# A change to a kernel

A Trainium2 kernel in raw Bass. Each change is traced through the code before it is run; then its result is given, and at the end why.

## The inputs

From the reference program:

~~~python
kernel_name = 'mk_xattn_ffn_d1_seqx_r4_b2c291'
~~~

The reference program's inputs, by name, type and shape:

~~~text
x: float32 [32, 128, 256]
ctx_1024: float32 [32, 128, 256]
itok_BxS_8_8191: int32 [32, 128]
itok_BxS2_1_8191: int32 [32, 128]
mask_BxSxS2_if1: int32 [32, 128, 128]
L0_xattn_W_q: float32 [256, 256]
L0_xattn_W_k: float32 [256, 256]
L0_xattn_W_v: float32 [256, 256]
L0_xattn_W_o: float32 [256, 256]
L0_ffn_W_exp: float32 [256, 1024]
L0_ffn_b_exp: float32 [1024]
L0_ffn_up_weights: float32 [10, 512, 2, 2]
L0_ffn_up_bias: float32 [1024]
L0_ffn_down_weights: float32 [10, 512, 2, 2]
L0_ffn_W_con: float32 [1024, 256]
L0_ffn_b_con: float32 [256]
L0_ffn_down_bias: float32 [256]
~~~

## The kernel

This version passes the check below. Parts that the changes do not touch are left out, as marked.

~~~python
from collections import namedtuple
from functools import partial
from contextlib import ExitStack
import concourse.bass as bass
from concourse import mybir
ALU = mybir.AluOpType
ACT = mybir.ActivationFunctionType
AX_X = mybir.AxisListType.X
F32 = mybir.dt.float32
F32R = mybir.dt.float32r
BF16 = mybir.dt.bfloat16
I32 = mybir.dt.int32
P = 128
BATCHES = 32
DM = 256
KD = DM // P
HEADS, HD = 16, 16
HID = 1024
HC = HID // P
GB = 4
G = BATCHES // GB
GT = GB * P
BLOCK_STAGES = 7
MIX_STAGES = 3
PARTS = 3
# ... lines 26 to 35 left out
FACTOR_AT = [HC * (2 ** (k + 1) - 2) for k in range(BLOCK_STAGES)]
FACTOR_N = HC * (2 ** (BLOCK_STAGES + 1) - 2)
MIX_UP = [(k, blk * 2 * s + sub, blk * 2 * s + sub + s, blk * s + sub)
          for k, s in enumerate((1, 2, 4)) for blk in range(HC // (2 * s)) for sub in range(s)]
MIX_DOWN = [x for k in (2, 1, 0) for x in MIX_UP if x[0] == k]
def build(nc, x, ctx_t, masks, pos, slopes, w_attn, w_exp_t, w_con, up_bias, out_bias,
          up_factors, down_factors, up_mix, down_mix, ones, out):
    part_scr = nc.dram_tensor("part_scr", (2, 2, PARTS, DM, GT), BF16).ap()
    pos_scr = nc.dram_tensor("pos_scr", (2, PARTS, P, GT), BF16).ap()
    max_scr = nc.dram_tensor("max_scr", (GB, PARTS * HEADS, P), BF16).ap()
    with ExitStack() as stack:
        def sb(name, shape, dt=F32):
            return stack.enter_context(nc.sbuf_tensor(name, shape, dt))
        def sem(name):
            return stack.enter_context(nc.semaphore(name))
        def region(name, *lives):
            tensors, size = [], 0
            for n, life in enumerate(lives):
                words = 0
                with ExitStack() as at_start:
                    for m, (shape, dt) in enumerate(life):
                        tensors.append(at_start.enter_context(nc.sbuf_tensor(f"{name}_{n}_{m}", [P, *shape], dt)))
                        count = 1
                        for d in shape:
                            count *= d
                        words += count // 2 if dt == BF16 else count
                size = max(size, words)
            sb(name, [P, size])
            return tensors
        ident = sb("ident", [P, P])
        ident_bf = sb("ident_bf", [P, P], BF16)
        x_all = sb("x_all", [P, BATCHES, DM])
        hid_bias = sb("hid_bias", [P, HC])
        upb = sb("upb", [P, HC])
        bias_sum = sb("bias_sum", [P, DM])
        mixw = [sb(f"mixw{d}", [P, MIX_STAGES, HC // 2, 4]) for d in range(2)]
# ... lines 72 to 76 left out
        row_least = sb("row_least", [P, 1])
        row_masked = sb("row_masked", [P, 1])
        masked = sb("masked", [P, GB], I32)
        mask_squares = x_all[:, BATCHES // 2:, :].rearrange("p b n -> p (b n)")
        all_masks = mask_squares.bitcast(I32)
        w_oh = sb("w_oh", [P, KD, DM], F32R)
        w_ol = sb("w_ol", [P, KD, DM], F32R)
# ... lines 84 to 89 left out
        ah = sb("ah", [P, KD, GT], F32R)
# ... lines 91 to 93 left out
        recip = sb("recip", [P, 2, HEADS])
        attn = sb("attn", [P, GB, DM])
        values_1 = sb("values1", [P, GB, HEADS, VW])
        mix_tmp = sb("mix_tmp", [P, MIX_TMP, DM + 1])
# ... lines 98 to 107 stand in the diff
        stack_ = ((HEADS, GT), BF16)
        (q_stack_0, k_stack_0, values_0, w2h, w2l, gh, gl) = region(
            "attend_mem", [stack_, stack_, ((GB, HEADS, VW), F32)],
            [*[((HC, DM), F32R)] * 2, *[((HID_BUFS, GT), F32R)] * 2])
        (q_stack_1, k_stack_1, wa, posi, posf, posr, posp, slope, outb, gf, x_res, y_out) = region(
            "odd_stack_mem", [stack_, stack_],
            [((4, KD, DM), F32), ((2, GT), I32), ((2, GT), F32), ((2, GT), F32), ((2, PARTS, GT), BF16), ((2,), F32),
             ((2, DM), F32)],
            [((HID_BUFS, GT), F32), *[((GB, DM), F32)] * 2])
# ... lines 117 to 119 left out
        psum = stack.enter_context(nc.psum_tensor("psum", [P, 8, 512], F32))
        wa_in = [sem(f"wa_in{w}") for w in range(4)]
        pos_in = sem("pos_in")
        all_masks_in, squares_done, least_found, rows_found, masked_full, masked_ready = (
            sem(n) for n in ("all_masks_in", "squares_done", "least_found", "rows_found", "masked_full", "masked_ready"))
# ... lines 125 to 137 left out
        pos_val, pos_hi, pos_rest, pos_mid, pos_split = (sem(f"pos_{n}") for n in ("val", "hi", "rest", "mid", "split"))
        pos_stored = sem("pos_stored")
# ... lines 140 to 153 left out
        pair_full = [sem(f"pair_full{c}") for c in range(2)]
        pair_free = [sem(f"pair_free{c}") for c in range(2)]
        turn_full = sem("turn_full")
        turn_free = sem("turn_free")
        pv_full = sem("pv_full")
        pv_free = sem("pv_free")
# ... lines 160 to 167 stand in the diff
            sem(n) for n in ("m_over", "m_zero", "m_safe", "m_hi", "m_rest", "m_mid", "m_split"))
        max_stored = [sem(f"max_stored{b}") for b in range(GB)]
        max_in = [sem(f"max_in{b}") for b in range(GB)]
        den_done = sem("den_done")
# ... lines 172 to 183 left out
        FIRST_STEP, LOOP_STEP, LOOP_TURNS, LAST_STEP = -2, 1, 2, G
        BUTTERFLIES = {G - 2: "down mixes", G - 1: "up mixes", G: "products"}
        def stages(step):
            return [g if 0 <= g < G else None for g in (step, step - 1, step + 2, step + 1)]
        SCORE_T = [("exp", 1, 2 * GB), ("max", 0, 0), ("turn_x", 2, 1), ("query", 2, 1)]
        SCORE = [("max", 0, 2 * GB), ("value", 3, 1), ("output", 1, 1)]
        PAIR = [("key", 3, 1), ("attn", 1, 1)]
# ... lines 191 to 200 left out
        pair_table = counts(PAIR)
# ... lines 202 to 208 left out
        def at(table, name, g):
            value = table[name, g.start]
            if isinstance(g.turn, int) and g.turn == 0 and isinstance(g.n, int):
                return value
            by = table[name, g.start + 2] - value
            return value + by * g.turn
# ... lines 215 to 219 left out
        def wait(eng, s, value):
            if not (isinstance(value, int) and value <= 0):
                eng.wait_ge(s, value)
        def wait_apart(eng, s, value):
            if isinstance(value, int):
                wait(eng, s, value)
            else:
                eng.wait_ge(s, value)
                eng.sem_inc(waits_passed, 1)
# ... lines 229 to 233 left out
        def pipeline(eng, step, begin=0):
            for j in range(begin, LOOP_STEP):
                step(None, *groups(j))
            with eng.Fori(0, LOOP_TURNS) as turn:
# ... lines 238 to 241 left out
        def norm_stats(g, batches):
            xg = x_all[:, bass.ds(GB * g, GB), :]
            for b in batches:
                last = nc.vector.bn_stats(stats[:, b, :], xg[:, b, :])
                if b == GB - 1:
                    last.then_inc(stats_done, 1)
# ... lines 248 to 252 left out
        def norm_apply(dve, g, n, batches=range(GB)):
            xg = x_all[:, bass.ds(GB * g, GB), :]
            if batches[0] == 0:
                dve.wait_ge(rstd_done, n + 1)
            for b in batches:
                last = nc.vector.tensor_scalar(xn[:, b, :], xg[:, b, :], mean_var[:, b, 0:1], rstd[:, b:b + 1],
                                               ALU.subtract, ALU.mult)
                if b == GB - 1:
                    last.then_inc(xn_done, 1)
        def norm_rstd(pool, n):
            wait_apart(pool, var_done, n + 1)
            nc.gpsimd.tensor_scalar(var_eps[:, :], mean_var[:, :, 1], EPS, None, ALU.add).then_inc(eps_done, 1)
            wait_apart(pool, eps_done, n + 1)
            nc.gpsimd.tensor_tensor(rstd[:, :], var_eps[:, :], neg_half[:, :], ALU.pow).then_inc(rstd_done, 1)
        def mixes():
            for d, (bufs, plan) in ((1, ([mix_spare[:, :, 0:DM], down_a], MIX_DOWN)), (0, ([mix_spare, wet], MIX_UP))):
# ... lines 269 to 271 left out
                    wa0, wb0, wa1, wb1 = (0, 1, 2, 3) if d == 0 else (0, 2, 1, 3)
                    yield src, dst, a, b, a, w[:, wa0:wa0 + 1], w[:, wb0:wb0 + 1]
                    yield src, dst, a, b, b, w[:, wa1:wa1 + 1], w[:, wb1:wb1 + 1]
        all_mixes = list(enumerate(mixes()))
# ... lines 276 to 283 stand in the diff
        def mix_source_ready(eng, n):
# ... lines 285 to 291 stand in the diff
                eng.wait_ge(mix_out, n)
        last_block = (BLOCK_STAGES - 1) % 2
        SLOT = [psum[:, 0:2, :], psum[:, 2:4, :]]
        PV, TURN = psum[:, 4, :], psum[:, 5, :]
        PAIR_BANK = [psum[:, 6, :], psum[:, 7, :]]
# ... lines 297 to 300 left out
        made_pieces += [tuple(w[:, c:c + HC // 2, :].rearrange(flat) for w in (w2h, w2l)) for c in (0, HC // 2)]
        def use(s, name, g):
            return at(slot_table[s], name, g)
        def max_use(g, i):
            return (i % 2, use(i % 2, "max", g) + i // 2) if g.start == 0 else (1, use(1, "max", g) + i)
        def bank_is_full(eng, s, name, g, c):
            if c == 0:
                eng.wait_ge(half_full[s], at(half_table[s], name, g) + 1)
            else:
                eng.wait_ge(slot_full[s], use(s, name, g) + 1)
        def round_of(g):
            return g.start // 2 + g.turn
        with nc.Block() as block:
            @block.sync
            def _(sp):
# ... lines 316 to 318 left out
                def load_ctx(g):
                    sp.dma_start(ctx_raw[:], ctx_t[bass.ds(g, 1)].rearrange("g p k n -> p (g k) n"))\
                        .then_inc(ctx_in, 16)
                def store_parts(g, pieces):
                    for n in pieces:
# ... lines 324 to 330 stand in the diff
                def load_max(g, b):
                    wait_apart(sp, max_stored[b], 16 * (g.n + 1))
                    sp.dma_start(q_stack[g.start % 2][SCORE_ROWS:SCORE_ROWS_M, :, b * P:(b + 1) * P],
                                 max_scr[b].rearrange("(a h) n -> a h n", a=PARTS)).then_inc(max_in[b], 16)
                def load_stacks(g, attend, half):
                    r = g.start % 2
                    if half == 0:
                        if g.start == 0:
                            sp.wait_ge(pos_stored, 32)
# ... lines 340 to 346 stand in the diff
                    for side, st, pieces in ((0, q_stack[r], [(0, 0, 3), (3, 0, 2), (5, 0, 1)]),
                                             (1, k_stack[r], [(0, 0, 3), (3, 1, 2), (5, 2, 1)])):
                        scr = part_scr[r, side].rearrange("a (i h) n -> (a i) h n", h=HEADS)
                        for row, part, n in pieces:
                            if side == 0 or n == 1:
                                src = scr[HD * part:HD * (part + n), :, tok]
                            else:
                                src = scr[None, HD * part:HD * (part + 1), :, tok].to_broadcast([n, HD, HEADS, GT // 2])
                            sp.dma_start(st[HD * row:HD * (row + n), :, tok], src).then_inc(stack_in[r][half], 16)
                        row = 6 * HD + (PARTS if side == 0 else 0)
# ... lines 357 to 366 stand in the diff
                        if maxima and store is not None:
                            store_max(maxima, store)
                        if maxima and load is not None:
                            load_max(maxima, load)
                    if project and project.start + 1 < G:
                        load_x(project.n + 1, (project.start + 1) % 2)
                    if value:
                        store_parts(value, (2, 3))
# ... lines 375 to 381 stand in the diff
                    if value:
                        load_stacks(value, attend, 0)
                    with_max(load=0)
# ... lines 385 to 396 left out
                    if g and g.start + 1 < G:
                        for half in range(2):
                            wait_apart(sp, ctx_split[half], g.n + 1)
                        load_ctx(g.n + 1)
# ... lines 401 to 406 stand in the diff
                            wait_apart(sp, stack_in[r][half], 16 * STACK_DMAS * round_of(g))
                        store_parts(g, (0, 1))
                    if butterfly == "down mixes":
                        sp.wait_ge(grow, BLOCK_STAGES - 1)
                        sp.dma_start(factors[:], down_factors).then_inc(factors_in, 16)
# ... lines 412 to 422 left out
                sp.dma_start(all_masks.rearrange("p (g b n) -> p g (b n)", g=G, n=P),
# ... lines 424 to 430 left out
                for r in range(2):
                    for half in range(2):
                        sp.wait_ge(stack_in[r][half], 16 * STACK_DMAS * G // 2)
                for b in range(GB):
                    sp.wait_ge(max_in[b], 16 * G)
            @block.gpsimd
            def _(pool):
# ... lines 438 to 444 left out
                def third_parts(g, pieces):
                    for n in pieces:
                        wait_apart(pool, part2_done, 4 * g.n + n + 1)
                        nc.gpsimd.tensor_tensor(parts[:, n, 2], rest[:, n % 2], parts[:, n, 1], ALU.subtract)\
                            .then_inc(parts_done, 1)
                def split_max(g, b):
# ... lines 451 to 461 left out
                    nc.gpsimd.tensor_tensor(t[:, 3], t[:, 2], m_parts[:, b, 0], ALU.subtract).then_inc(m_rest, 1)
                    wait_apart(pool, m_rest, n)
                    nc.gpsimd.tensor_copy(m_parts[:, b, 1], t[:, 3]).then_inc(m_mid, 1)
                    wait_apart(pool, m_mid, n)
# ... lines 466 to 477 stand in the diff
                    if project and project.start == 0:
                        for r in range(2):
                            nc.gpsimd.memset(values[r][:], 1.0).then_inc(ones_ready, 1)
                    if project:
                        wait_apart(pool, ctx_high, 2 * project.n + 1)
                        nc.gpsimd.tensor_tensor(cl[:, 0], ctx_raw[:, 0], ch[:, 0].bitcast(F32), ALU.subtract)\
                            .then_inc(ctx_split[0], 1)
# ... lines 485 to 488 left out
            def _(act):
# ... lines 490 to 495 left out
                def take_rows(g, b):
                    act.wait_ge(turn_full, turn_at("rows", g, b) + 1)
                    nc.scalar.activation(max_rows[:, b, :], TURN.bitcast(BF16)[0:PARTS * HEADS, 0:P],
                                         ACT.Copy).then_inc(turn_free, 1)
                def take_values(g, c):
                    bank_is_full(act, 1, "value", g, c)
                    out_ = nc.scalar.activation(values[g.start % 2][:, 2 * c:2 * c + 2, :, 0:HD],
                                                SLOT[1][:, c, :].rearrange("p (b h d) -> p b h d", b=2, h=HEADS),
                                                ACT.Copy)
# ... lines 505 to 510 stand in the diff
                        act.wait_ge(pair_full[n - 2], at(pair_table, "key", g) + 1)
                    src = SLOT[0][:, n, :] if n < 2 else PAIR_BANK[n - 2]
                    nc.scalar.activation(parts[:, n, 0], src, ACT.Copy,
                                         scale=HD ** -0.5 if n < 2 else 1.0).then_inc(part1_done, 1)
                def second_part(g, n):
                    s, count = ((rest_done, g.n), (slot_free[0], use(0, "query", g)),
                                *((pair_free[m], at(pair_table, "key", g)) for m in range(2)))[n]
                    act.wait_ge(s, count + 1)
                    nc.scalar.activation(parts[:, n, 1], rest[:, n % 2], ACT.Copy).then_inc(part2_done, 1)
                def take_blocks(n):
                    if n == 0:
                        act.wait_ge(mix_out, N_MIX)
                    act.wait_ge(pre_full, n + 1)
                    nc.scalar.activation(mix_spare[:, 2 * n:2 * n + 2, :], SLOT[0][:, :, 0:DM + 1], ACT.Copy)\
                        .then_inc(pre_free, 1)
                def take_product(n):
                    act.wait_ge(made_full, n + 1)
                    nc.scalar.activation(made_pieces[n][0], SLOT[1].rearrange("p a n -> p (a n)"), ACT.Copy)\
                        .then_inc(made_high, 1)
                for w in range(4):
                    act.wait_ge(wa_in[w], 16)
                    nc.scalar.activation(w_high_part[w][:], wa[:, w], ACT.Copy).then_inc(w_high, 1)
                def step(butterfly, maxima, attend, project, value):
                    if project and project.start == 1:
                        act.wait_ge(all_masks_in, 16)
                        nc.scalar.activation(mask_squares, all_masks, ACT.Square).then_inc(squares_done, 1)
                    for i in range(2 * GB):
# ... lines 538 to 545 left out
                        if maxima and i in (4, 6):
                            take_rows(maxima, i // 2 - 2)
                        for n, (src, dst, a, b, o, wfirst, wsecond) in mix_turn(butterfly, i):
# ... lines 549 to 551 left out
                            nc.scalar.activation(mix_tmp[:, n % MIX_TMP, 0:src.shape[2]], src[:, a, :], ACT.Copy,
                                                 scale=wfirst).then_inc(mix_first, 1)
                        if butterfly == "products" and i in (2, 4):
# ... lines 555 to 559 left out
                    if butterfly == "up mixes":
                        take_product(0)
                    if maxima:
                        take_rows(maxima, 2)
                    if project:
                        for c in range(2):
                            bank_is_full(act, 0, "turn_x", project, c)
                            nc.scalar.activation(xh[:, c, :], SLOT[0][:, c, :], ACT.Copy).then_inc(x_high, 1)
                    if butterfly == "down mixes":
                        take_blocks(0)
                    if butterfly == "up mixes":
                        take_product(1)
                    if butterfly == "products":
                        take_product(4)
                    if value:
# ... lines 575 to 593 stand in the diff
                        second_part(project, 1)
                opening(step)
                pipeline(act, step)
            @block.vector
            def _(dve):
                turned = TURN.rearrange("p (h v) -> p h v", v=VW)
                def reduce_max(g, i):
# ... lines 601 to 603 left out
                    nc.vector.tensor_reduce(neg_max[:, b, s * HH:(s + 1) * HH],
                                            SLOT[slot].rearrange("p a (h n) -> p (a h) n", n=P),
                                            AX_X, ALU.max, negate=True).then_inc(slot_free[slot], 1)
# ... lines 607 to 609 left out
                def normalise(g, b):
# ... lines 611 to 617 left out
                    nc.vector.tensor_tensor(attn[:, b].rearrange("p (h d) -> p h d", d=HD), turned[:, :, 0:HD],
                                            recip[:, b % 2][:, :, None].to_broadcast([P, HEADS, HD]),
                                            ALU.mult).then_inc(turn_free, 1)
                def make_rest(g, n):
                    dve.wait_ge(part1_done, 4 * g.n + n + 1)
                    wait(dve, parts_done, 4 * g.n + n - 1)
                    src = SLOT[0][:, n, :] if n < 2 else PAIR_BANK[n - 2]
                    nc.vector.scalar_tensor_tensor(rest[:, n % 2], src, HD ** -0.5 if n < 2 else 1.0,
                                                   parts[:, n, 0], ALU.mult, ALU.subtract)\
                        .then_inc((rest_done, slot_free[0], *pair_free)[n], 1)
                def grow_blocks(d, k):
                    done = d * (BLOCK_STAGES - 1) + k - 1
                    if k == 1:
                        dve.wait_ge(factors_in, 16 * (d + 1))
                        if d == 1:
                            dve.wait_ge(pre_full, HC // 2)
                        prev = factors[:, 0:FACTOR_AT[1]].rearrange("p (c j) -> p c j", c=HC)
                    else:
                        dve.wait_ge(grow, done)
                        prev = blocks[(k - 1) % 2].rearrange("p c j -> p (c j)")[:, 0:HC * 2 ** k]\
                            .rearrange("p (c j) -> p c j", c=HC)
                    n = 2 ** k
                    fac = factors[:, FACTOR_AT[k]:FACTOR_AT[k] + 2 * HC * n].rearrange("p (c o j) -> p c o j", c=HC, o=2)
                    dst = blocks[k % 2].rearrange("p c j -> p (c j)")[:, 0:2 * HC * n].rearrange(
                        "p (c o j) -> p c o j", c=HC, o=2)
                    nc.vector.tensor_tensor(dst, prev[:, :, None, :].to_broadcast([P, HC, 2, n]), fac, ALU.mult)\
                        .then_inc(grow, 1)
                def split_product_low(n):
                    dve.wait_ge(made_high, n + 1)
                    high, low = made_pieces[n]
                    nc.vector.tensor_tensor(low, SLOT[1].rearrange("p a n -> p (a n)"), high.bitcast(F32), ALU.subtract)\
                        .then_inc(made_free, 1)
                def split_weight(w):
                    dve.wait_ge(w_high, w + 1)
                    nc.vector.tensor_tensor(w_low_part[w][:], wa[:, w], w_high_part[w][:].bitcast(F32), ALU.subtract)\
                        .then_inc(w_split, 1)
                def split_positions():
                    dve.wait_ge(pos_in, 48)
                    for side in range(2):
                        nc.vector.tensor_scalar(posf[:, side], posi[:, side], slope[:, side:side + 1], None,
                                                ALU.mult).then_inc(pos_val, 1)
                    dve.wait_ge(pos_val, 2)
                    nc.vector.tensor_copy(posp[:, :, 0], posf[:]).then_inc(pos_hi, 1)
                    dve.wait_ge(pos_hi, 1)
                    nc.vector.tensor_tensor(posr[:], posf[:], posp[:, :, 0], ALU.subtract).then_inc(pos_rest, 1)
                    dve.wait_ge(pos_rest, 1)
                    nc.vector.tensor_copy(posp[:, :, 1], posr[:]).then_inc(pos_mid, 1)
                    dve.wait_ge(pos_mid, 1)
                    nc.vector.tensor_tensor(bias_sum[:], outb[:, 0], outb[:, 1], ALU.add).then_inc(bias_ready, 1)
                    nc.vector.tensor_tensor(posp[:, :, 2], posr[:], posp[:, :, 1], ALU.subtract).then_inc(pos_split, 1)
                def step(butterfly, maxima, attend, project, value):
                    if project:
                        dve.wait_ge(x_in[project.start % 2], 16 * (round_of(project) + 1))
# ... lines 671 to 692 stand in the diff
                            nc.vector.scalar_tensor_tensor(dst[:, o, :], src[:, b, :], wsecond,
                                                           mix_tmp[:, n % MIX_TMP, 0:src.shape[2]], ALU.mult,
                                                           ALU.add).then_inc(mix_out, 1)
                        if butterfly == "down mixes":
                            for k in {6: (1, 2, 3), 7: (4, 5)}.get(i, ()):
                                grow_blocks(0, k)
                        if butterfly == "products" and i == 0:
                            dve.wait_ge(mix_out, 2 * N_MIX)
                            nc.vector.tensor_tensor(hid_bias[:], wet[:, :, DM], upb[:], ALU.add).then_inc(bias_ready, 1)
                        if butterfly == "products" and i == 4:
                            split_product_low(3)
                        if butterfly == "products" and i == 2:
                            norm_stats(0, range(GB))
                            norm_measure(dve, G)
                        if butterfly == "products" and i == 6:
                            norm_apply(dve, 0, G)
                    if attend:
                        take_heads(attend, GB - 1)
                    if butterfly == "products":
                        split_product_low(4)
                    if butterfly == "down mixes":
                        grow_blocks(0, BLOCK_STAGES - 1)
                    if butterfly == "up mixes":
# ... lines 716 to 718 left out
                    if butterfly == "up mixes":
                        split_product_low(1)
                    if project:
                        if project.start == 0:
                            split_weight(1)
                        for c in range(2):
                            dve.wait_ge(x_high, 2 * project.n + c + 1)
                            low = nc.vector.tensor_tensor(xl[:, c, :], SLOT[0][:, c, :], xh[:, c, :].bitcast(F32),
# ... lines 727 to 741 stand in the diff
                    if value:
                        dve.wait_ge(mask_in, 16 * (value.n + 1))
                        nc.vector.tensor_scalar(mask_add[value.start % 2][:], mask_raw[:], 0.0, MASKED,
                                                ALU.is_equal, ALU.mult).then_inc(mask_ready, 1)
# ... lines 746 to 751 left out
                    if attend:
                        for c in range(2):
                            bank_is_full(dve, 1, "output", attend, c)
                            xg = x_all[:, bass.ds(GB * attend.n + 2 * c, 2), :].rearrange("p b n -> p (b n)")
                            out_ = nc.vector.tensor_tensor(xg, SLOT[1][:, c, :], xg, ALU.add)
# ... lines 757 to 764 stand in the diff
                nc.vector.tensor_scalar(masked[:], TURN[:, 0:GB], -2.0, None, ALU.mult).then_inc(masked_ready, 1)
                pipeline(dve, step)
            @block.tensor
            def _(pe):
                pe.wait_ge(ident_ready, 4)
                def score_half(slot, count, r, i, rows, transposed, with_masks):
                    b, s = divmod(i, 2)
                    wait(pe, slot_free[slot], count)
# ... lines 773 to 797 left out
                def turn_heads(g, b):
                    pe.wait_ge(pv_free, 4 * g.n + b + 1)
                    wait(pe, turn_free, turn_at("heads", g, b))
# ... lines 801 to 804 left out
                def turn_attn(g, b):
                    pe.wait_ge(turn_free, turn_at("heads", g, b) + 1)
                    for c in range(2):
                        if b == 0:
                            wait(pe, pair_free[c], at(pair_table, "attn", g))
                        last = nc.tensor.transpose(PAIR_BANK[c][:, b * P:(b + 1) * P],
                                                   attn[:, b, c * P:(c + 1) * P], ident[:, :])
                        if b == GB - 1:
                            last.then_inc(pair_full[c], 1)
# ... lines 814 to 819 left out
                def turn_others(maxima, attend, i):
                    if maxima and i in (4, 6, 8):
                        turn_max(maxima, i // 2 - 2)
# ... lines 823 to 830 left out
                def tokens_product(name, g, c, a_h, a_l, w):
                    if c == 0:
                        wait(pe, slot_free[1], use(1, name, g))
                        if g.start == 0:
                            pe.wait_ge(w_split, w + 1)
                    for j in range(2):
                        tok = slice((2 * c + j) * P, (2 * c + j + 1) * P)
                        last = split_product(SLOT[1][:, c, j * DM:(j + 1) * DM],
# ... lines 839 to 845 left out
                def turn_tokens(g):
                    pe.wait_ge(xn_done, g.n + 1)
                    wait(pe, slot_free[0], use(0, "turn_x", g))
                    for c in range(2):
                        for b in range(GB):
                            last = nc.tensor.transpose(SLOT[0][:, c, b * P:(b + 1) * P], xn[:, b, c * P:(c + 1) * P],
                                                       ident[:, :])
                        last.then_inc((half_full, slot_full)[c][0], 1)
                def exp_blocks(g, n):
# ... lines 855 to 860 left out
                    for c in range(2):
                        last = nc.tensor.matmul(SLOT[0][:, c, 0:DM + 1], blocks[last_block][:, 2 * n + c, :],
                                                wet[:, 2 * n + c, :], start=True, stop=True)
                    last.then_inc(pre_full, 1)
                def make_product(g, n):
                    if n in (0, 2):
                        pe.wait_ge(slot_free[1], use(1, "output", g))
                        if n == 0:
                            pe.wait_ge(mix_out, 2 * N_MIX)
# ... lines 870 to 875 left out
                    for q in range(2):
                        for j in range(4 if n < 3 else 2):
                            if n < 2:
                                last = nc.tensor.transpose(SLOT[1][:, q, j * P:(j + 1) * P],
                                                           wet[:, 4 * q + j, n * P:(n + 1) * P], ident[:, :])
# ... lines 881 to 883 left out
                            else:
                                c = 4 * (n - 3) + 2 * q + j
                                last = nc.tensor.matmul(SLOT[1][:, q, j * DM:(j + 1) * DM], blocks[1 - last_block][:, c, :],
                                                        down_a[:, c, :], start=(j == 0), stop=True, skip_group_check=True)
                    last.then_inc(made_full, 1)
                def step(with_masks, butterfly, maxima, attend, project, value):
                    if butterfly == "up mixes":
                        pe.wait_ge(pre_free, HC // 2)
                    if maxima and maxima.start == 0:
                        pe.wait_ge(ones_in[0], 32)
                    if maxima and maxima.start == 1:
                        pe.wait_ge(ones_in[1], 32)
                    if maxima:
                        pe.wait_ge(mask_ready, maxima.n + 1)
                    for i in range(2 * GB + 3):
# ... lines 899 to 903 left out
                        if maxima and i < 2 * GB:
                            if i % GB == 0:
                                pe.wait_ge(stack_in[maxima.start % 2][i // GB], 16 * STACK_DMAS * (round_of(maxima) + 1))
                            score_half(*max_use(maxima, i), maxima.start % 2, i, SCORE_ROWS, False, with_masks)
                        if value and i < 2:
                            if i == 0:
                                for c in range(2):
                                    pe.wait_ge(ctx_split[c], value.n + 1)
                                if value.start == 0:
# ... lines 913 to 918 stand in the diff
                            turn_max(attend, GB - 1)
                        if i < 2 * GB:
                            turn_others(maxima, attend, i)
                        if attend and 1 <= i <= 2 * GB:
                            weigh(attend, i - 1)
                        if butterfly == "products" and i in (2, 4, 8):
                            make_product(attend, {2: 2, 4: 3, 8: 4}[i])
                        if butterfly == "up mixes" and 2 * GB <= i < 2 * GB + 2:
                            make_product(attend, i - 2 * GB)
                        if butterfly == "down mixes" and i > 2 * GB:
                            exp_blocks(attend, i - 2 * GB - 1)
                        if value and i == 2 * GB:
# ... lines 931 to 938 stand in the diff
                        pe.wait_ge(slot_free[0], use(0, "query", project))
                        if project.start == 0:
                            pe.wait_ge(w_split, 1)
                        for m in range(2):
                            projection(SLOT[0][:, m, :], m, 0, xh, xl).then_inc((half_full, slot_full)[m][0], 1)
                    if butterfly == "down mixes":
                        exp_blocks(attend, 2)
                    if attend:
                        if butterfly == "up mixes":
                            pe.wait_ge(made_free, 2)
                        if butterfly == "products":
                            pe.wait_ge(made_free, 4)
                        for c in range(2):
                            pe.wait_ge(pair_free[c], at(pair_table, "attn", attend) + 1)
                        for c in range(2):
                            tokens_product("output", attend, c, ah, al, 3)
                    if butterfly == "down mixes":
# ... lines 956 to 970 left out
        with nc.Block() as block:
            @block.sync
            def _(sp):
                with sp.Fori(0, G) as g:
                    wait_apart(sp, y_done, 2 * g + 2)
                    sp.dma_start(out[bass.ds(GB * g, GB)].rearrange("b p n -> p b n"), y_out[:]).then_inc(stored, 16)
                sp.wait_ge(stored, 16 * G)
            @block.gpsimd
            def _(pool):
                def residual(g):
                    wait_apart(pool, stored, 16 * g)
                    nc.gpsimd.tensor_tensor(x_res[:], x_all[:, bass.ds(GB * g, GB), :],
                                            bias_sum[:, None, :].to_broadcast([P, GB, DM]), ALU.add)\
                        .then_inc(res_ready, 1)
                residual(0)
                with pool.Fori(1, G) as g:
                    norm_rstd(pool, g + G)
                    residual(g)
            @block.scalar
            def _(act):
                def take_tokens(g):
                    for c in range(2):
                        act.wait_ge(t_full[c], g + 1)
                        nc.scalar.activation(xh[:, c, :], T[c], ACT.Copy).then_inc(t_high, 1)
                def hidden(g):
                    for c in range(HC):
# ... lines 997 to 1004 left out
                with act.Fori(0, G - 1) as g:
                    hidden(g)
                    take_tokens(g + 1)
                hidden(G - 1)
            @block.vector
            def _(dve):
                def split_tokens(g):
                    for c in range(2):
                        dve.wait_ge(t_high, 2 * g + c + 1)
                        nc.vector.tensor_tensor(xl[:, c, :], T[c], xh[:, c, :].bitcast(F32), ALU.subtract)\
                            .then_inc(t_free[c], 1)
                def hidden(g, chunks):
                    for c in chunks:
                        dve.wait_ge(g_done, 8 * g + c + 1)
                        buf = c % HID_BUFS
                        nc.vector.tensor_tensor(gl[:, buf], gf[:, buf], gh[:, buf].bitcast(F32), ALU.subtract)\
# ... lines 1021 to 1029 left out
                with dve.Fori(0, G - 1) as g:
                    hidden(g, range(2))
                    norm_stats(g + 1, range(GB))
                    norm_measure(dve, g + 1 + G)
                    hidden(g, range(2, 5))
                    norm_apply(dve, g + 1, g + 1 + G)
                    hidden(g, range(5, HC))
                    split_tokens(g + 1)
                    finish(g)
                hidden(G - 1, range(HC))
                finish(G - 1)
            @block.tensor
            def _(pe):
                def turn_tokens(g):
                    pe.wait_ge(xn_done, g + 1 + G)
                    for c in range(2):
                        wait(pe, t_free[c], g)
                        for b in range(GB):
                            last = nc.tensor.transpose(T[c][:, b * P:(b + 1) * P], xn[:, b, c * P:(c + 1) * P],
                                                       ident[:, :])
                        last.then_inc(t_full[c], 1)
# ... lines 1051 to 1061 left out
                def down(g, c):
                    pe.wait_ge(g_split, 8 * g + c + 1)
                    for b in range(GB):
                        tok = slice(b * P, (b + 1) * P)
                        for i, (t, w) in enumerate(((gh, w2h), (gl, w2h), (gh, w2l))):
                            last = nc.tensor.matmul(Y[b // 2][:, (b % 2) * DM:(b % 2 + 1) * DM], t[:, c % HID_BUFS, tok],
                                                    w[:, c, :], start=(c == 0 and i == 0 and b % 2 == 0),
                                                    stop=(c == HC - 1 and i == 2), skip_group_check=True)
                    last.then_inc(ffn_used, 1)
                def group_ffn(g, ahead):
                    for c in range(2):
                        pe.wait_ge(t_free[c], g + 1)
                    for c in range(HC):
                        up(g, c)
                        if c >= LAG and c < HC - 1:
                            down(g, c - LAG)
                    if ahead:
                        turn_tokens(g + 1)
                    for c in range(HC - 1 - LAG, HC):
                        down(g, c)
                turn_tokens(0)
                with pe.Fori(0, G - 1) as g:
                    group_ffn(g, True)
                group_ffn(G - 1, False)
def _mix_weights(w, np):
    out = np.empty((P, MIX_STAGES, HC // 2, 4), w.dtype)
# ... lines 1088 to 1090 left out
def _block_factors(w, np):
    i = np.arange(P)[:, None, None, None]
    c = np.arange(HC)[None, :, None, None]
# ... lines 1094 to 1100 left out
def kernel(x, ctx_1024, itok_BxS_8_8191, itok_BxS2_1_8191, mask_BxSxS2_if1, L0_xattn_W_q, L0_xattn_W_k,
# ... lines 1102 to 1108 left out
    mask = arr(mask_BxSxS2_if1).reshape(G, GB, P, P)
    pos = np.stack([arr(itok_BxS_8_8191), arr(itok_BxS2_1_8191)], 0).reshape(2, G, 1, GT)
# ... lines 1111 to 1114 left out
    def side_order(w):
        return w.T.reshape(DM, HEADS, HD).transpose(0, 2, 1).reshape(DM, DM)
    weights = [side_order(arr(L0_xattn_W_q)), side_order(arr(L0_xattn_W_k)), arr(L0_xattn_W_v).T, arr(L0_xattn_W_o).T]
    arrays = {
        "x": arr(x),
        "ctx_t": arr(ctx_1024).reshape(G, GT, KD, P).transpose(0, 3, 2, 1),
        "masks": np.stack([mask.transpose(0, 2, 1, 3), mask.transpose(0, 3, 1, 2)], 2),
        "pos": np.broadcast_to(pos, (2, G, HEADS, GT)).reshape(2, P, GT).transpose(1, 0, 2),
        "slopes": np.tile(np.stack([-slope, slope], 1), (G, 1)),
# ... lines 1124 to 1126 left out
        "up_bias": arr(L0_ffn_up_bias).reshape(HC, P).T,
        "out_bias": np.broadcast_to(np.stack([arr(L0_ffn_b_con), arr(L0_ffn_down_bias)]), (P, 2, DM)),
# ... lines 1129 to 1138 left out
    args.append(nc.dram_tensor("out_x", (BATCHES, P, DM), F32, kind="ExternalOutput").ap())
# ... lines 1140 to 1142 left out
~~~

## The check

Each version is built for the chip and then run in the instruction-level simulator with its race detector on. The run must end, and the outputs must be finite and agree with the reference within bounds. A version can fail by a data race, a semaphore race, a deadlock, NaN or inf, wrong values, a read of memory that it has not written, or a refusal by the build. The simulator fills memory that was never written with NaN and refuses most reads of bytes that still belong to an earlier tile.

## Change 1, to the kernel above

~~~diff
--- before.py
+++ after.py
@@ -98,10 +98,10 @@
         tokens = ((KD, GT), F32R)
         weight = ((KD, DM), F32R)
         (xn, xh, xl, rest, ctx_raw, parts, w_qh, w_ql, w_kh, w_kl,
-         mix_spare, factors, wet, down_a, block0, block1) = region(
+         mix_spare, down_a, factors, wet, block0, block1) = region(
             "project_mem",
             [((GB, DM), F32), tokens, tokens, ((2, GT), F32), ((KD, GT), F32), ((4, PARTS, GT), BF16), *[weight] * 4],
-            [((HC, DM + 1), F32), ((FACTOR_N,), F32), ((HC, DM + 1), F32), ((HC, DM), F32), *[((HC, P), F32)] * 2])
+            [((HC, DM + 1), F32), ((HC, DM), F32), ((FACTOR_N,), F32), ((HC, DM + 1), F32), *[((HC, P), F32)] * 2])
         blocks = [block0, block1]
         (w_vh, w_vl, ch, cl, mask_raw, w1h, w1l) = region(
             "value_mem", [weight, weight, tokens, tokens, ((2, GB, P), I32)], [((KD, HID), F32R)] * 2)
@@ -160,8 +160,9 @@
         x_high, a_high, ctx_high = (
             sem(n) for n in ("x_high", "a_high", "ctx_high"))
         ctx_split = [sem(f"ctx_split{c}") for c in range(2)]
-        part1_done, rest_done, part2_done, parts_done, parts_stored = (
-            sem(n) for n in ("part1_done", "rest_done", "part2_done", "parts_done", "parts_stored"))
+        part1_done, rest_done, part2_done, parts_done = (
+            sem(n) for n in ("part1_done", "rest_done", "part2_done", "parts_done"))
+        parts_stored = [sem(f"{side}_parts_stored") for side in ("q", "k")]
         mask_ready = sem("mask_ready")
         stack_in = [[sem(f"stack_in{r}{half}") for half in range(2)] for r in range(2)]
         m_over, m_zero, m_safe, m_hi, m_rest, m_mid, m_split = (
@@ -276,8 +277,8 @@
         N_MIX = len(all_mixes) // 2
         STAGE_MIX = N_MIX // MIX_STAGES
         def mix_turn(butterfly, i):
-            if butterfly == "down mixes" and i >= 3:
-                return all_mixes[5 * (i - 3):min(5 * (i - 2), N_MIX)]
+            if butterfly == "down mixes" and i >= 4:
+                return all_mixes[6 * (i - 4):6 * (i - 3)]
             if butterfly == "up mixes":
                 return all_mixes[N_MIX + 3 * i:N_MIX + 3 * (i + 1)]
             return []
@@ -285,7 +286,7 @@
             if n == 0:
                 eng.wait_ge(small_in, 48)
                 eng.wait_ge(wc_in, 16)
-                eng.wait_ge(parts_stored, 64 * G)
+                eng.wait_ge(parts_done, 4 * G)
             elif n == N_MIX:
                 eng.wait_ge(pre_free, HC // 2)
             elif n % STAGE_MIX == 0:
@@ -324,7 +325,7 @@
                         wait_apart(sp, parts_done, 4 * g.n + n + 1)
                         side, m = n // 2, n % 2
                         sp.dma_start(part_scr[g.start % 2, side, :, m * P:(m + 1) * P, :].rearrange("a p n -> p a n"),
-                                     parts[:, n]).then_inc(parts_stored, 16)
+                                     parts[:, n]).then_inc(parts_stored[side], 16)
                 def store_max(g, b):
                     wait_apart(sp, turn_free, turn_at("rows", g, b) + 1)
                     sp.dma_start(max_scr[b], max_rows[:, b, :]).then_inc(max_stored[b], 16)
@@ -340,7 +341,8 @@
                         if g.start == 1:
                             sp.wait_ge(w_split, 4)
                             load_ones(1)
-                        wait_apart(sp, parts_stored, 64 * (g.n + 1))
+                        for side in range(2):
+                            wait_apart(sp, parts_stored[side], 32 * (g.n + 1))
                     if attend is not None:
                         wait_apart(sp, slot_full[0], use(0, "exp", attend) + GB * (half + 1))
                     tok = HALF_TOKENS[half]
@@ -357,10 +359,6 @@
                         sp.dma_start(st[row:row + PARTS, :, tok], pos_scr[side][:, bass.ds(HEADS * g.n, HEADS), tok])\
                             .then_inc(stack_in[r][half], 16)
                 def step(butterfly, maxima, attend, project, value):
-                    if project and project.start == 1:
-                        sp.wait_ge(pos_split, 1)
-                        for side in range(2):
-                            sp.dma_start(pos_scr[side].rearrange("a p n -> p a n"), posp[:, side]).then_inc(pos_stored, 16)
                     if attend:
                         store_max(attend, GB - 1)
                     def with_max(store=None, load=None):
@@ -375,7 +373,7 @@
                     if attend:
                         load_max(attend, GB - 1)
                     if butterfly == "down mixes":
-                        sp.wait_ge(parts_stored, 64 * G)
+                        sp.wait_ge(parts_stored[1], 32 * G)
                         sp.dma_start(factors[:], up_factors).then_inc(factors_in, 16)
                         sp.dma_start(wet[:], w_exp_t).then_inc(wet_in, 16)
                     with_max(store=0)
@@ -401,6 +399,10 @@
                     if g and g.start == G - 1:
                         sp.wait_ge(slot_full[0], use(0, "query", g) + 1)
                         sp.dma_start(mix_spare[:, :, 0:DM], w_con).then_inc(wc_in, 16)
+                    if project and project.start == 0:
+                        sp.wait_ge(pos_split, 1)
+                        for side in range(2):
+                            sp.dma_start(pos_scr[side].rearrange("a p n -> p a n"), posp[:, side]).then_inc(pos_stored, 16)
                     if g:
                         r = g.start % 2
                         for half in range(2):
@@ -466,12 +468,14 @@
                     nc.gpsimd.tensor_tensor(m_parts[:, b, 2], t[:, 3], m_parts[:, b, 1], ALU.subtract)\
                         .then_inc(m_split, 1)
                 def step(butterfly, maxima, attend, project, value):
+                    if project and not maxima:
+                        norm_rstd(pool, project.n)
                     for b in range(GB):
                         if maxima:
                             split_max(maxima, b)
                         if value and b == 0:
                             third_parts(value, (2, 3))
-                        if project and b == 1:
+                        if project and maxima and b == 1:
                             norm_rstd(pool, project.n)
                     if butterfly == "products":
                         norm_rstd(pool, G)
@@ -505,6 +509,8 @@
                     if c == 1:
                         out_.then_inc(slot_free[1], 1)
                 def first_part(g, n):
+                    if n % 2 == 0:
+                        wait(act, parts_stored[n // 2], 32 * g.n)
                     if n < 2:
                         bank_is_full(act, 0, "query", g, n)
                     else:
@@ -575,19 +581,18 @@
                         take_values(value, 1)
                     if butterfly == "down mixes":
                         take_blocks(1)
+                    if attend:
+                        for c in range(2):
+                            act.wait_ge(pair_full[c], at(pair_table, "attn", attend) + 1)
+                            nc.scalar.activation(ah[:, c, :], PAIR_BANK[c], ACT.Copy).then_inc(a_high, 1)
                     if project:
                         act.wait_ge(ctx_in, 16 * (project.n + 1))
                         for c in range(2):
                             nc.scalar.activation(ch[:, c], ctx_raw[:, c], ACT.Copy).then_inc(ctx_high, 1)
-                    if attend:
-                        for c in range(2):
-                            act.wait_ge(pair_full[c], at(pair_table, "attn", attend) + 1)
-                            nc.scalar.activation(ah[:, c, :], PAIR_BANK[c], ACT.Copy).then_inc(a_high, 1)
                     if butterfly == "down mixes":
                         take_blocks(2)
                         take_blocks(3)
                     if project:
-                        wait(act, parts_stored, 64 * project.n)
                         first_part(project, 0)
                         first_part(project, 1)
                         second_part(project, 0)
@@ -671,22 +676,24 @@
                     for i in range(2 * GB):
                         if maxima:
                             reduce_max(maxima, i)
+                        if project and not maxima and i == 1:
+                            norm_apply(dve, project.n, project.n)
                         if value and i in (1, 2):
                             make_rest(value, i + 1)
                         if attend and i >= 3 and i % 2:
                             normalise(attend, (i - 3) // 2)
                         if attend and i >= 2 and i % 2 == 0:
                             take_heads(attend, i // 2 - 1)
-                        if project and i < GB:
+                        if project and maxima and i < GB:
                             norm_stats(project.n, [i])
-                        if project and i == GB:
+                        if project and i == (GB if maxima else 0):
+                            if not maxima:
+                                norm_stats(project.n, range(GB))
                             norm_measure(dve, project.n)
                             if project.start == 0:
                                 split_weight(0)
-                        if project and i >= 6:
+                        if project and maxima and i >= 6:
                             norm_apply(dve, project.n, project.n, range(2 * i - 12, 2 * i - 10))
-                        if project and project.start == 1 and i == 7:
-                            split_positions()
                         for n, (src, dst, a, b, o, wfirst, wsecond) in mix_turn(butterfly, i):
                             mix_source_ready(dve, n)
                             dve.wait_ge(mix_first, n + 1)
@@ -727,15 +734,20 @@
                                                           ALU.subtract)
                             if c == 1:
                                 low.then_inc(slot_free[0], 1)
-                    if project:
-                        dve.wait_ge(ctx_high, 2 * project.n + 2)
-                        nc.vector.tensor_tensor(cl[:, 1], ctx_raw[:, 1], ch[:, 1].bitcast(F32), ALU.subtract)\
-                            .then_inc(ctx_split[1], 1)
                     if attend:
                         for c in range(2):
                             dve.wait_ge(a_high, 2 * attend.n + c + 1)
                             nc.vector.tensor_tensor(al[:, c, :], PAIR_BANK[c], ah[:, c, :].bitcast(F32),
                                                     ALU.subtract).then_inc(pair_free[c], 1)
+                    if project:
+                        dve.wait_ge(ctx_high, 2 * project.n + 2)
+                        nc.vector.tensor_tensor(cl[:, 1], ctx_raw[:, 1], ch[:, 1].bitcast(F32), ALU.subtract)\
+                            .then_inc(ctx_split[1], 1)
+                        if project.start == 0:
+                            split_positions()
+                        if project.start == 1:
+                            dve.wait_ge(squares_done, 1)
+                            nc.vector.tensor_reduce(row_least[:], mask_squares, AX_X, ALU.min).then_inc(least_found, 1)
                     if butterfly == "up mixes":
                         for k in range(1, BLOCK_STAGES):
                             grow_blocks(1, k)
@@ -757,8 +769,6 @@
                             if c == 1:
                                 out_.then_inc(slot_free[1], 1)
                 opening(step)
-                dve.wait_ge(squares_done, 1)
-                nc.vector.tensor_reduce(row_least[:], mask_squares, AX_X, ALU.min).then_inc(least_found, 1)
                 dve.wait_ge(least_found, 1)
                 nc.vector.tensor_scalar(row_masked[:], row_least[:], 0.0, None, ALU.is_equal).then_inc(rows_found, 1)
                 dve.wait_ge(masked_full, 1)
@@ -913,6 +923,8 @@
                                     pe.wait_ge(w_split, 2)
                             wait(pe, pair_free[i], at(pair_table, "key", value))
                             projection(PAIR_BANK[i], i, 1, ch, cl).then_inc(pair_full[i], 1)
+                        if project and i == 2 * GB + 1:
+                            turn_tokens(project)
                         if attend and s == 1 and b >= 1:
                             turn_heads(attend, b - 1)
                         if attend and i == 0:
@@ -931,8 +943,6 @@
                             tokens_product("value", value, 0, ch, cl, 2)
                         if i >= 2 * GB:
                             turn_others(maxima, attend, i)
-                        if project and i == 2 * GB + 1:
-                            turn_tokens(project)
                         if value and i == 2 * GB + 1:
                             tokens_product("value", value, 1, ch, cl, 2)
                     if project:
~~~

### Trace

1. Hunks in order.
- `project_mem`, second life: `down_a` moves before `factors` and `wet`.
- `parts_stored` splits into a q and a k semaphore.
- `mix_turn`: down mixes run at i = 4..7, six each.
- `mix_source_ready`, n = 0: waits `parts_done` 4*G, no longer the stores.
- `store_parts` increments `parts_stored[side]`; `load_stacks` waits for both sides.
- SP: the `pos_scr` store moves to the first step's end; the `factors`/`wet` loads wait for `parts_stored[1]` only.
- Pool: `norm_rstd` comes first when there is no maxima.
- ACT: `first_part` waits per side; the `ah` copy precedes the `ch` copy.
- DVE: norms run early without maxima; `al` precedes `cl`; `split_positions` and the mask reduction move.
- PE: `turn_tokens` moves up within i = 9.

2. Offsets in `project_mem`, in 4-byte words per partition. First life: `xn` 0-1024, `xh` -2048, `xl` -3072, `rest` -4096, `ctx_raw` -5120, `parts` -8192 (768 per n: n=0 5120-5888, n=1 5888-6656, n=2 6656-7424, n=3 7424-8192), then four weights of 512 to 10240. FACTOR_N = 8*254 = 2032. Old second life: `mix_spare` 0-2056, `factors` 2056-4088, `wet` 4088-6144, `down_a` 6144-8192, blocks to 10240. New: `mix_spare` 0-2056, `down_a` 2056-4104, `factors` 4104-6136, `wet` 6136-8192, blocks unchanged. The total stays 10240, so space is no issue. `factors` now lies on `ctx_raw`, all of parts 0 and the start of parts 1; `wet` lies on the rest of parts 1 and parts 2 and 3.

3. Is `down_a` free when the first down mix writes it? It covers `xl`, `rest` and eight words of `ctx_raw`. The wait is `eng.wait_ge(parts_done, 4 * G)`, whose last increments come from Pool's `third_parts` after reading `rest`. The last key projection waited on both `ctx_split` counts, so `ctx_raw` was read. The last query projection, the reader of `xl`, preceded its parts. No `parts` byte is in `down_a`, so dropping the store wait there is sound.

4. Mix count: 12 butterflies with two results each give N_MIX = 24. i = 4..7 yields 0-5, 6-11, 12-17, 18-23. The old five-at-a-time form covered the same 24.

5. Reuse of `parts` between groups: `wait(act, parts_stored[n // 2], 32 * g.n)` runs at n = 0 and n = 2. Each side has two stores of 16 per group, so 32*g.n is the full total so far and group g's stores cannot be in flight yet. n = 1 and 3 follow on ACT, and parts 1 and 2 of each n depend on part 0. This closes.

6. Which stores must be finished before `factors` lands? In step G-2 = 6, value is group 7 and project is None. SP stored group 7's `(0, 1)` at the end of step 5, incrementing `parts_stored[0]` to 256. In step 6 it issues `store_parts(value, (2, 3))`, then `sp.wait_ge(parts_stored[1], 32 * G)`, then `sp.dma_start(factors[:], up_factors)`. The old single count of 64*G covered all four stores; the new wait covers the k side only.

7. Could another wait cover the q stores of group 7? `load_stacks(value, attend, 0)` waits for both sides, but stands after the `factors` load. ACT's waits reach only 32*7 = 224 for side 0, that is groups 0-6. `parts_done` says the bytes were written, not that the store has read them. The stack loads for group 7 come later still. No printed wait on `parts_stored[0]` at 256 precedes the load.

8. Could queue order cover it? Both stores come from SP, 128 partitions each. The Trainium skill's DMA page says completion is not FIFO per issuing engine and tells authors to use the completion semaphore. It also says an increment is a strongly ordered write after every earlier write of its SDMA engine; with 16 engines on both stores the later k increments would then imply the q writes landed. That is an argument for the silicon; it is not an order carried by the semaphore waited on. For a detector that follows semaphores, the read of `parts[:, 0]` and `parts[:, 1]` at 5120-6656 and the writes of `factors` and `wet` over those words are unordered.

9. Positions: in step -2 DVE issues the `cl` split, then `split_positions`; SP first waits for `ctx_split`, loads the next context, then waits `pos_split`. `pos_in` comes from a prologue load. No cycle shows. `load_stacks` of group 0 still waits `pos_stored` 32, which also precedes group 1's stack writes over `posp`.

10. Mask reduction: ACT squares at the start of step -1, unchanged; DVE waits `squares_done` later in step -1. ACT's square needs only the mask load. `least_found` still precedes its reader. The guard on reloading that half of `x_all` is in omitted lines.

11. Norms without maxima (steps -2 and -1): DVE i = 0 does stats and measure, Pool's first work is `norm_rstd`, and DVE i = 1 applies. Pool waits only on DVE's i = 0. In step -1, rewriting `xn` follows group 0's transposes through `x_high`. Order is kept.

12. PE: `turn_tokens` at i = 9 needs `xn_done` from DVE's i = 7, which needs `turn_heads(attend, 2)` at PE i = 7 and weights up to i = 8. `turn_heads(attend, 3)` is needed only by later DVE work. No cycle. The ACT and DVE swaps match each other: `a_high` then `ctx_high` on ACT, `al` then `cl` on DVE.

13. Weighing: counts, deadlock and normal reuse close. What remains is the `factors` and `wet` load over group 7's q parts, whose stores signal `parts_stored[0]`, while SP waits `parts_stored[1]`. The layout move created the `factors` overlap in the same change that narrowed the wait. The forecast is a data race on SBUF; the main doubt is whether same-queue order is credited to the two stores.

Verdict before the run: it fails with a data race (chance of passing: 39 in 100).

### Result

The version passed the check.

## Why change 1 passed

A near version deadlocked:

~~~text
DeadlockException: Deadlock detected!
simulate(): machine quiescent with 23 timeline(s) still parked — deadlock:
  core 0 I-1203: parked on SemWait { wait: SyncWait { sync_type: semaphore, id: 154, ant_name: Some("pair_free0"), wait_mode: sem_ge_imm, wait_value: Some(1), wait_reg: None }, receive_overhead_ns: 8 }
  core 0 I-1875: parked on SemWait { wait: SyncWait { sync_type: semaphore, id: 144, ant_name: Some("rstd_done"), wait_mode: sem_ge_imm, wait_value: Some(2), wait_reg: None }, receive_overhead_ns: 7 }
[cut]
~~~

From that version to this one:

~~~diff
--- before.py
+++ after.py
@@ -469,4 +469,6 @@
                         .then_inc(m_split, 1)
                 def step(butterfly, maxima, attend, project, value):
+                    if project and not maxima:
+                        norm_rstd(pool, project.n)
                     for b in range(GB):
                         if maxima:
@@ -474,5 +476,5 @@
                         if value and b == 0:
                             third_parts(value, (2, 3))
-                        if project and b == 1:
+                        if project and maxima and b == 1:
                             norm_rstd(pool, project.n)
                     if butterfly == "products":
~~~

The easiest break is step -1, where `maxima` is None, `project` is group 1 and `value` is group 0. DVE now runs `norm_apply(dve, project.n, project.n)` at i = 1, before `make_rest(value, i + 1)`; it waits for `rstd_done` 2. Pool therefore must not put anything that depends on `make_rest` ahead of `norm_rstd`. The added `if project and not maxima:` / `norm_rstd(pool, project.n)` before the b loop ensures that.

The near version ran `norm_rstd` at b == 1, after `third_parts(value, (2, 3))` at b == 0. That call waits for `part2_done` 3, from ACT's `second_part(value, 2)`, which waits for `pair_free[0]` 1, from `make_rest(value, 2)`, queued behind the parked `norm_apply`. Both printed waits fit: I-1203 on `pair_free0` 1 and I-1875 on `rstd_done` 2. The middle Pool wait is cut from the message, so it is likely. The rule, in-order engine queues forming a cycle, comes from the code and message. Step -2 has no `value`, hence no cycle.

The `factors` and `wet` loads passed too. Their hazard is a write after the q stores' reads, and the Trainium skill's DMA page says a later completed descriptor on one engine's queue guarantees that earlier ones finished reading. That the checker credits this is likely, not shown.

On a chip. No chip run of this version is shown, and a pass in the simulator leaves that open.

The trace in hindsight. Step 8 went wrong. It called the order of the two SP stores "not an order carried by the semaphore waited on" and assumed the detector ignores it. The hazard is only that group 7's q stores still read `parts`. Both q and k stores leave SP from 128 partitions, so the same 16 engines serve them, and the Trainium skill's DMA page guarantees that earlier reads on one queue are finished when a later descriptor completes. `sp.wait_ge(parts_stored[1], 32 * G)` thus suffices for those bytes. Step 8 argued about landed writes, the wrong half, and step 13 ranked it first regardless.

Step 11 stated the protecting fact, "Pool's first work is `norm_rstd`", but never followed `third_parts`, `second_part` and `make_rest` in step -1, and its "Pool waits only on DVE's i = 0" holds only for that first work. The counts in steps 2, 4 and 5 stand on recount. Step 12 finds no cycle, which holds, but it asks for more than DVE's i = 7 needs: the last `take_heads` before it is that of batch 2, at i = 6, so the weighing at PE i = 8 is not required.

To carry over. When a wait on one engine moves ahead of other work, follow every engine feeding it and check that none queues work needing the displaced instructions first. For a buffer reloaded after a DMA store, ask whether the store must have finished reading or writing, since same-queue completion on the same engines covers the former.
